# Adaptive-norm block with gated linear recurrence and 4-bit-weight gated feed-forward

A Trainium2 kernel in raw Bass, and a series of changes to it. Each change is traced through the code, then its result is given.

The kernel works on tiles of 512 tokens, each split into four subtiles of 128 rows, and runs a prologue followed by one step per tile. The prologue turns the 4-bit packed weights into pairs of float32r tensors (`W1`/`W2`, `V1`/`V2`), computes the modulation vectors and does the gated attention part of the first batch. A step computes the feed-forward of tile n in NCH chunks and interleaves the normalisation and gating of tile n + TPB and the scan of tile n + 1. Sync moves the data, with scratch tensors in DRAM between phases; PE does the products and transposes, the scalar engine the sigmoids, splits and Squares, the vector engine the products and scans, and pool the residual parts `W2`, `V2` and `H2`, the reciprocal roots and the final add. Counting semaphores order the engines, and those named in `STARTED` begin at START = 1.

## The inputs

The reference program's inputs, by name, type and shape:

~~~text
L0_attn_u: float32 [4, 2048, 512]
L0_attn_a: float32 [512]
L0_attn_b: float32 [512]
L0_attn_c: float32 [512]
L0_attn_d: float32 [512]
L0_attn_gate_w: float32 [512, 512]
L0_attn_gate_b: float32 [512]
L0_attn_d_lr_u: float32 [512, 4]
L0_attn_d_lr_v: float32 [4, 512]
L0_ffn_gate_up_packed: int32 [2816, 64]
L0_ffn_gate_up_scales: float16 [4, 2816]
L0_ffn_down_packed: int32 [512, 176]
L0_ffn_down_scales: float16 [11, 512]
L0_c: float32 [4, 512]
L0_wmod: float32 [512, 3072]
~~~

## The kernel

This version passes the check below. Parts that the changes do not touch are left out, as marked.

~~~python
import numpy as np
import concourse.bass as bass
from concourse import mybir
from contextlib import ExitStack
F32 = mybir.dt.float32
F32R = mybir.dt.float32r
F16 = mybir.dt.float16
I32 = mybir.dt.int32
ALU = mybir.AluOpType
ACT = mybir.ActivationFunctionType
P = 128
def adaln_block_kernel(nc, u, a, b, c, d, gate_w, gate_b, d_lr_u, d_lr_v,
                       gu_packed, gu_scales, dn_packed, dn_scales, cond, wmod, out):
    NB, T, D = u.shape
    HID = gu_packed.shape[0] // 2
    RANK = d_lr_u.shape[1]
    NMOD = wmod.shape[1] // D
    TOK = 512
    NSUB = TOK // P
    TPB = T // TOK
    DC = D // P
    NCH = HID // P
    WPG = P // 8
    SHIFT_UP = 2.0 ** 14
    LN_EPS = 1e-5
    RMS_EPS = 1e-6
    SA, CA, GA, SB, CB, GB = range(6)
    xv = u.rearrange("b (j s p) d -> (b j) s p d", p=P, s=NSUB)
    ov = out.rearrange("b (j s p) d -> (b j) s p d", p=P, s=NSUB)
    ug_dram = nc.dram_tensor("ug_scratch", [NB * TPB, P, DC, TOK], F32).ap()
    xn_dram = nc.dram_tensor("xnew_scratch", [NB * TPB, NSUB, P, D], F32).ap()
    gb_dram = nc.dram_tensor("gb_scratch", [NB, D], F32).ap()
    with ExitStack() as ctx:
        def sb(name, shape, dt, scope=ctx):
            return scope.enter_context(nc.sbuf_tensor(name, shape, dt))
        def pb(name):
            return ctx.enter_context(nc.psum_tensor(name, [P, 512], F32))
        def sem(name):
            return ctx.enter_context(nc.semaphore(name))
        W1 = sb("gu_w1", [P, DC, 2 * HID], F32R)
        W2 = sb("gu_w2", [P, DC, 2 * HID], F32R)
        WG = sb("gate_wT", [P, DC, D], F32)
        chan = sb("chan", [P, DC, TOK], F32)
        xa = sb("xa", [P, 2, D], F32)
        xb = sb("xb", [P, 2, D], F32)
        two = sb("two", [P, 2, D], F32)
        ugo = sb("ugo", [P, 2, TOK], F32)
        ident = sb("ident", [P, P], F32)
        vec = sb("vec", [P, 5, DC], F32)
# ... lines 50 to 63 left out
        rsP = sb("rsP", [P, 2, 2], F32)
        ssq = sb("ssq", [P, NSUB], F32)
        rms = sb("rms", [P, NSUB, 2], F32)
        consts = sb("consts", [P, 3], F32)
        k_pow = consts[:, 0:1]
        k_eps = consts[:, 1:3]
        vecs = sb("vecs", [P, 5, DC], F32)
        aa = vecs[:, 0, :]
        f0 = vecs[:, 1, :]
        bc_ = vecs[:, 2, :]
        dlr = vecs[:, 3, :]
        deff = vecs[:, 4, :]
        cT = sb("cT", [P, DC, NB], F32)
        crow, csig = xb[0:NB, 0, :], xb[0:NB, 1, :]
        gwr = chan
        with ExitStack() as early:
            wm = sb("wm", [P, 2, DC, D], F32, early)
            mrow = sb("mrow", [NB, NMOD * D], F32, early)
            mtmp = sb("mtmp", [NB, D], F32, early)
        V1 = sb("dn_w1", [P, NCH, D], F32R)
        V2 = sb("dn_w2", [P, NCH, D], F32R)
        with ExitStack() as early:
            gpk = sb("gu_words", [P, 2 * NCH, D // 8], I32, early)
            dpk = sb("dn_words", [P, DC, HID // 8], I32, early)
            scl = sb("scales", [P, 2, 2 * HID], F16, early)
            raw = sb("raw", [P, 2, 512], F32, early)
            nib = sb("nib", [P, 2 * HID], I32, early)
            ident16 = sb("ident16", [P, P], F16, early)
        X1 = sb("ffn_x1", [P, DC, TOK], F32R)
        X2 = sb("ffn_x2", [P, DC, TOK], F32R)
        S = sb("silu_up", [P, 2, TOK], F32)
        H1 = sb("h1", [P, 2, TOK], F32R)
        H2 = sb("h2", [P, 2, TOK], F32R)
        ysc = sb("y_scaled", [P, 2, D], F32)
        gbB = sb("gb_rows", [P, D], F32)
        yo = [ugo[:, 0, :], ugo[:, 1, :], ysc[:, 0, :], ysc[:, 1, :]]
        fin = [xb[:, 0, :], xb[:, 1, :], two[:, 0, :], two[:, 1, :]]
        bank = [pb("bank0"), pb("bank1")]
        gps = pb("gate_ps")
        ups = pb("up_ps")
        yps = [pb(f"y_ps{s}") for s in range(NSUB)]
        dq_banks = [ups] + yps
        NDQ = len(dq_banks)
        modps = gps
        S_ = {n: sem(n) for n in """
            cond_in vec_in lr_in gw_in gpk_in dpk_in ident_ok const_ok
            csig_ok silu_ok cT_mm cT_ok mod_mm mod_row modt_mm modt_ok mod_fix gb_saved
            gw_mm gw_ok gw_dve vec_tanh vec_fix
            dq_mm dq_top dq_nib dq_raw dq_w1 dq_w2
            a_stat a_mv a_eps a_rstd a_norm xT_mm hT_ok modA_ok gate_mm gate_sig ug_done
            um_done lr_mm lr_prod lr_sum d_eff d_tmp coef_ok
            p_first p_scan carry_ok p_mul yT_ok yT_mm x_new p_stat p_mv p_eps p_rstd p_norm hT2_mm modP_ok x_next
            x1_ok x2_ok g_mm u_mm sig_ok gs_ok h_ok h1_ok h2_ok d_mm
            y_mm sq_ok rms_a rms_ok y_used out_ok gb_in
        """.split()}
        wm_in = [sem(f"wm_in{i}") for i in range(2)]
        scl_in = [sem(f"scl_in{i}") for i in range(2)]
        xa_in = [sem(f"xa_in{i}") for i in range(2)]
        xb_in = [sem(f"xb_in{i}") for i in range(2)]
        fin_in = [sem(f"fin_in{i}") for i in range(NSUB)]
        ug_out = [sem(f"ug_out{i}") for i in range(2)]
        ug_in = sem("ug_in")
        xn_out = [sem(f"xn_out{i}") for i in range(2)]
        y_out = [sem(f"y_out{i}") for i in range(NSUB)]
        START = 1
        STARTED = {"dve": [S_[k] for k in ("gs_ok", "h_ok", "y_used")],
                   "pool": [S_[k] for k in ("out_ok", "h2_ok")],
                   "pe": [S_[k] for k in ("y_mm", "d_mm")], "sp": y_out}
        GROUPS = [("gu", g, 1) for g in range(DC)] + [("dn", c_, min(4, NCH - c_)) for c_ in range(0, NCH, 4)]
        FIXES = 4
        UNITS = []
        for gi, (kind, c0, nc_) in enumerate(GROUPS):
            if kind == "gu":
                UNITS += [(gi, o, min(4, 2 * NCH - o), kind, c0, P * o) for o in range(0, 2 * NCH, 4)]
            else:
                UNITS += [(gi, c_, DC, kind, c0 + c_, 0) for c_ in range(nc_)]
        NU = len(UNITS)
        GROUP_END = [sum(1 for x in UNITS if x[0] <= gi) for gi in range(len(GROUPS))]
        def dq_blocks(uu):
            gi, b0, nb_, kind, ch, col = UNITS[uu]
            n_ = GROUPS[gi][2]
            v = nib[:, :].bitcast(F16)
            for i in range(nb_):
                blk = b0 + i if kind == "gu" else i * n_ + b0
                yield v[:, 2 * P * blk + 1:2 * P * (blk + 1):2]
        def dq_dst(uu, which):
            gi, b0, nb_, kind, ch, col = UNITS[uu]
            w = (W1, W2) if kind == "gu" else (V1, V2)
            return w[which][:, ch, col:col + P * nb_]
        MODS = [CA, SA, GA, GB, CB, SB]
        PROLOGUE = []
        todo = list(range(NU))
        def some(n_):
            return [("dq", todo.pop(0)) for _ in range(min(n_, len(todo)))]
# ... lines 158 to 173 left out
        MOD_T = [0, 1] + [x[1] for x in PROLOGUE if x[0] == "modT"]
        A_ORDER = [("xT", 0), ("xT", 1), ("xT", 2), ("xT", 3), ("gate", 0), ("gate", 1), ("gate", 2), ("gate", 3)]
        P_ORDER = [("yT", 0), ("yT", 1), ("yT", 2), ("hT2", 0), ("yT", 3), ("hT2", 1), ("hT2", 2), ("hT2", 3)]
# ... lines 177 to 188 left out
        class Banks:
            def __init__(self):
                self.hist = []
            def take(self, eng, piece, m=None, r=None, bt=None):
                if len(self.hist) >= 2:
                    freed(eng, *self.hist[-2])
                if piece[0] == "lr":
                    self.hist[-2] = (piece, m, r, bt)
                    return bank[0]
                self.hist.append((piece, m, r, bt))
                return bank[(len(self.hist) - 1) % 2]
        def bank_of(piece, j, with_a):
            order = {"xT": A_ORDER, "gate": A_ORDER, "lr": [piece]}.get(piece[0], P_ORDER)
            return bank[order.index(piece) % 2]
        block = ctx.enter_context(nc.Block())
        @block.sync
        def _(sp):
            for first in STARTED["sp"]:
                sp.sem_inc(first, START)
            wmv = wmod.rearrange("(k p) (i d) -> i p k d", p=P, d=D)
            def load_mod(t):
                if t >= 2:
                    sp.wait_ge(S_["mod_mm"], t - 1)
                sp.dma_start(wm[:, t % 2, :, :], wmv[MODS[t]]).then_inc(wm_in[t % 2], 16)
            def load_scales(gi):
                kind, c0, n_ = GROUPS[gi]
                if gi >= 2:
                    sp.wait_ge(S_["dq_raw"], GROUP_END[gi - 2])
                if kind == "gu":
                    src, size = gu_scales[c0:c0 + 1, :], 2 * HID
                else:
                    src, size = dn_scales[c0:c0 + n_, :].rearrange("g o -> (g o)").unsqueeze(0), n_ * D
                sp.dma_start(scl[:, gi % 2, 0:size], src.broadcast_to([P, size])).then_inc(scl_in[gi % 2], 16)
# ... lines 222 to 224 left out
            for s in range(2):
                sp.dma_start(xa[:, s, :], xv[0, s, :, :]).then_inc(xa_in[s], 16)
            sp.dma_start(gwr[:, :, :], gate_w.rearrange("(c p) d -> p c d", p=P)).then_inc(S_["gw_in"], 16)
            gsrc = gu_packed.rearrange("(c w j) k -> j w c k", w=WPG, j=8)
            for j in range(8):
# ... lines 230 to 241 left out
            def load_x_attn(m, s):
                if not (isinstance(m, int) and 4 * m + s < 2):
                    sp.wait_ge(S_["xT_mm"], 4 * m + s - 1)
                sp.dma_start(xa[:, s % 2, :], xv[m, s, :, :]).then_inc(xa_in[s % 2], 16)
            def store_ug(m, e):
                sp.wait_ge(S_["ug_done"], 4 * m + e + 1)
                sp.dma_start(ug_dram[m, :, e, :], ugo[:, e % 2, :]).then_inc(ug_out[e % 2], 16)
            def load_ug(r, m):
                if m is not None:
                    sp.wait_ge(S_["ug_done"], 4 * m + 4)
                else:
                    sp.wait_ge(S_["x2_ok"], 4 * r)
                for k in range(2):
                    sp.wait_ge(ug_out[k], 32 * r + 32)
                sp.dma_start(chan[:, :, :], ug_dram[r, :, :, :]).then_inc(ug_in, 16)
            def load_x_prep(r, s, first):
                if s < 2:
                    if not first:
                        sp.wait_ge(S_["p_norm"], 4 * r)
                        sp.wait_ge(y_out[s], START + 16 * r - 16)
                        sp.wait_ge(xn_out[s % 2], 32 * r)
                else:
                    sp.wait_ge(xn_out[s % 2], 32 * r + 16)
                    sp.wait_ge(S_["p_norm"], 4 * r + s - 1)
                sp.dma_start(xb[:, s % 2, :], xv[r, s, :, :]).then_inc(xb_in[s % 2], 16)
            def store_x_new(r, s):
                sp.wait_ge(S_["x_new"], 4 * r + s + 1)
                sp.dma_start(xn_dram[r, s, :, :], xb[:, s % 2, :]).then_inc(xn_out[s % 2], 16)
            def load_x_final(n, s, r):
                if r is not None and s < 2:
                    sp.wait_ge(S_["p_norm"], 4 * r + s + 3)
                    sp.wait_ge(xn_out[s % 2], 32 * r + 32)
                elif r is not None:
                    sp.wait_ge(S_["hT2_mm"], 4 * r + s + 1)
                else:
                    sp.wait_ge(y_out[s], START + 16 * n)
                    sp.wait_ge(xn_out[s % 2], 32 * n + 32)
                sp.dma_start(fin[s], xn_dram[n, s, :, :]).then_inc(fin_in[s], 16)
            def store_out(n, s):
                sp.wait_ge(S_["out_ok"], START + 4 * n + s + 1)
                sp.dma_start(ov[n, s, :, :], fin[s]).then_inc(y_out[s], 16)
            def prep(r, m, first=False):
                load_ug(r, m)
                load_x_prep(r, 0, first)
                load_x_prep(r, 1, first)
                for s in range(NSUB):
                    store_x_new(r, s)
                    if s < 2:
                        load_x_prep(r, s + 2, first)
            for item in PROLOGUE:
                kind, q = item[0], item[1]
                if kind == "norm" and item[2] == 1:
                    load_x_attn(q, 2)
                    load_x_attn(q, 3)
                    if q < TPB - 1:
                        pass
                if kind == "gate" and item[2] == 0 and q < TPB - 1:
                    load_x_attn(q + 1, 0)
                    load_x_attn(q + 1, 1)
                if kind == "mod" and q < NMOD - 1:
                    load_mod(q + 1)
                if kind == "modT" and q == 4:
                    sp.wait_ge(S_["mod_fix"], 2 * FIXES)
                    sp.dma_start(gb_dram, mrow[:, GB * D:(GB + 1) * D]).then_inc(S_["gb_saved"], 16)
                if kind == "gate":
                    store_ug(q, item[2])
                if kind == "dq" and UNITS[q][1] == 0 and UNITS[q][0] + 1 < len(GROUPS) and UNITS[q][0] >= 1:
                    load_scales(UNITS[q][0] + 1)
                if kind == "sum":
                    load_x_prep(0, 0, True)
                    load_x_prep(0, 1, True)
                    load_ug(0, TPB - 1)
            for s in range(NSUB):
                store_x_new(0, s)
                if s < 2:
                    load_x_prep(0, s + 2, True)
            def step(n, j, with_a, with_p):
                m, r = n + TPB, n + 1
                if j == 0:
                    if not isinstance(n, int) or n > 0:
                        sp.wait_ge(S_["out_ok"], START + 4 * n)
                    sp.wait_ge(S_["dq_w2"], NU)
                    sp.wait_ge(S_["gb_saved"], 16)
                    bt = n // TPB if isinstance(n, int) else (n_batch[0])
                    sp.dma_start(gbB[:, :], gb_dram[bt:bt + 1, :].broadcast_to([P, D]) if isinstance(bt, int)
                                 else gb_dram[bass.ds(bt, 1), :].broadcast_to([P, D])).then_inc(S_["gb_in"], 16)
                if with_a:
                    for s in range(NSUB):
                        load_x_attn(m, s)
                    for e in range(DC):
                        store_ug(m, e)
                if with_p:
                    prep(r, m if with_a else None, first=False)
                for s in range(NSUB):
                    load_x_final(n, s, r if with_p else None)
                for s in range(NSUB):
                    store_out(n, s)
            n_batch = [None]
            with sp.Fori(0, NB - 1) as bt:
                n_batch[0] = bt
                for j in range(TPB):
                    step(TPB * bt + j, j, True, True)
            for j in range(TPB):
                step(TPB * (NB - 1) + j, j, False, j < TPB - 1)
            for s in range(NSUB):
                sp.wait_ge(y_out[s], START + 16 * NB * TPB)
            sp.wait_ge(S_["gb_saved"], 16)
            for k in range(2):
                sp.wait_ge(xn_out[k], 32 * NB * TPB)
                sp.wait_ge(ug_out[k], 32 * NB * TPB)
        @block.gpsimd
        def _(pool):
            for first in STARTED["pool"]:
                pool.sem_inc(first, START)
            nc.gpsimd.memset(ident[:, :], 0.0).then_inc(S_["const_ok"], 1)
            nc.gpsimd.memset(k_pow[:, :], -0.5).then_inc(S_["const_ok"], 1)
            nc.gpsimd.memset(k_eps[:, 0:1], LN_EPS).then_inc(S_["const_ok"], 1)
            nc.gpsimd.memset(k_eps[:, 1:2], RMS_EPS * SHIFT_UP ** -2).then_inc(S_["const_ok"], 1)
            pool.wait_ge(S_["const_ok"], 4)
            nc.gpsimd.affine_select(out=ident[:, :], in_=ident[:, :], compare_op=ALU.not_equal, fill=1.0,
                                    base=0, pattern=[[-1, P]], channel_multiplier=1).then_inc(S_["ident_ok"], 1)
            pool.wait_ge(S_["ident_ok"], 1)
            nc.gpsimd.tensor_copy(ident16[:, :], ident[:, :]).then_inc(S_["ident_ok"], 1)
            def rstd(mv, rs, s, got, mid, done, idx):
                pool.wait_ge(S_[got], idx + 1)
                nc.gpsimd.tensor_tensor(rs[:, s % 2, 0:1], mv[:, s % 2, 1:2], k_eps[:, 0:1],
                                        ALU.add).then_inc(S_[mid], 1)
                pool.wait_ge(S_[mid], idx + 1)
                nc.gpsimd.tensor_tensor(rs[:, s % 2, 1:2], rs[:, s % 2, 0:1], k_pow[:, :],
                                        ALU.pow).then_inc(S_[done], 1)
            def rstd_a(m, s):
                rstd(mvA, rsA, s, "a_mv", "a_eps", "a_rstd", 4 * m + s)
            def rstd_p(r, s):
                rstd(mvP, rsP, s, "p_mv", "p_eps", "p_rstd", 4 * r + s)
            def final(n):
                for s in range(NSUB):
                    pool.wait_ge(S_["sq_ok"], 4 * n + s + 1)
                    nc.gpsimd.tensor_tensor(rms[:, s, 0:1], ssq[:, s:s + 1], k_eps[:, 1:2],
                                            ALU.add).then_inc(S_["rms_a"], 1)
                    pool.wait_ge(S_["rms_a"], 4 * n + s + 1)
                    nc.gpsimd.tensor_tensor(rms[:, s, 1:2], rms[:, s, 0:1], k_pow[:, :],
                                            ALU.pow).then_inc(S_["rms_ok"], 1)
            def dq_low(uu):
                pool.wait_ge(S_["dq_w1"], uu + 1)
                nc.gpsimd.tensor_tensor(dq_dst(uu, 1), raw[:, uu % 2, 0:P * UNITS[uu][2]], dq_dst(uu, 0).bitcast(F32),
                                        ALU.subtract).then_inc(S_["dq_w2"], 1)
            def chunk_h2(n, i):
                q = NCH * n + i
                pool.wait_ge(S_["h1_ok"], q + 1)
                nc.gpsimd.tensor_tensor(H2[:, i % 2, :], S[:, i % 2, :], H1[:, i % 2, :].bitcast(F32),
                                        ALU.subtract).then_inc(S_["h2_ok"], 1)
            rstd_a(0, 0)
            rstd_a(0, 1)
            for item in PROLOGUE:
                kind, q = item[0], item[1]
                if kind == "norm":
                    rstd_a(q, 2 * item[2])
                    rstd_a(q, 2 * item[2] + 1)
                if kind == "dq":
                    dq_low(q)
                if kind == "yT":
                    rstd_p(0, q)
            def step(n, with_a, with_p):
                for i in range(NCH):
                    chunk_h2(n, i)
                    if with_a and i in (0, 1):
                        rstd_a(n + TPB, 2 * i)
                        rstd_a(n + TPB, 2 * i + 1)
                    if with_p:
                        for s in {7: (0, 1), 8: (2,), 9: (3,)}.get(i, ()):
                            rstd_p(n + 1, s)
                final(n)
                for s in range(NSUB):
                    pool.wait_ge(fin_in[s], 16 * n + 16)
                    pool.wait_ge(S_["y_used"], START + 4 * n + s + 1)
                    nc.gpsimd.tensor_tensor(fin[s], yo[s], fin[s], ALU.add).then_inc(S_["out_ok"], 1)
            with pool.Fori(0, NB - 1) as bt:
                for j in range(TPB):
                    step(TPB * bt + j, True, True)
            for j in range(TPB):
                step(TPB * (NB - 1) + j, False, j < TPB - 1)
        @block.scalar
        def _(act):
            def batch_cols(dst, rows, bt, done):
                for i, row in enumerate(rows):
                    src = modT[:, bass.ds(bt, 1), row, :] if not isinstance(bt, int) else modT[:, bt:bt + 1, row, :]
                    ins = nc.scalar.activation(dst[:, i:i + 1, :], src, ACT.Copy)
                ins.then_inc(S_[done], 1)
                act.wait_ge(S_[done], bt + 1)
            def x_evac(m, s, j, first_piece_wait):
                if j == 0 and s == 0:
                    batch_cols(modA, (SA, CA), bt_of(m), "modA_ok")
                act.wait_ge(S_["xT_mm"], 4 * m + s + 1)
                if s == 0 and first_piece_wait is not None:
                    act.wait_ge(S_["x2_ok"], first_piece_wait)
                if s == 0 and isinstance(m, int) and m in range(1, TPB):
                    act.wait_ge(S_["ug_done"], 4 * m)
                src = bank_of(("xT", s), j, True)
                for c_ in range(DC):
                    ins = nc.scalar.activation(chan[:, c_, P * s:P * (s + 1)], src[:, P * c_:P * (c_ + 1)],
                                               ACT.Identity, bias=modA[:, 0, c_:c_ + 1], scale=modA[:, 1, c_:c_ + 1])
                ins.then_inc(S_["hT_ok"], 1)
            def gate_sig(m, e):
                act.wait_ge(S_["gate_mm"], 4 * m + e + 1)
                if e < 2:
                    if isinstance(m, int):
                        if m:
                            act.wait_ge(S_["ug_done"], 4 * m + e - 1)
                    else:
                        act.wait_ge(y_out[2 + e], START + 16 * (m - TPB))
                        act.wait_ge(S_["hT2_mm"], 4 * (m - TPB) + 4)
                else:
# ... lines 454 to 456 left out
            def h_evac(r, s, j_r, ffn_before):
                if j_r == 0 and s == 0:
                    batch_cols(modP, (SB, CB), bt_of(r), "modP_ok")
                act.wait_ge(S_["hT2_mm"], 4 * r + s + 1)
                src = bank_of(("hT2", s), 0, True)
                for c_ in range(DC):
                    ins = nc.scalar.activation(chan[:, c_, P * s:P * (s + 1)], src[:, P * c_:P * (c_ + 1)],
                                               ACT.Identity, bias=modP[:, 0, c_:c_ + 1], scale=modP[:, 1, c_:c_ + 1])
                ins.then_inc(S_["x_next"], 1)
            def split_x(r, c_, ffn_before):
                if c_ == 0:
                    act.wait_ge(S_["x_next"], 4 * r + 4)
                    if ffn_before:
                        act.wait_ge(S_["u_mm"], NCH * r)
                nc.scalar.activation(X1[:, c_, :], chan[:, c_, :], ACT.Copy).then_inc(S_["x1_ok"], 1)
            def chunk_sig(n, i):
                q = NCH * n + i
                act.wait_ge(S_["g_mm"], q + 1)
                act.wait_ge(S_["h2_ok"], START + (q - 1 if i else q))
                if i == 1 and not (isinstance(n, int) and n == 0):
                    act.wait_ge(S_["sq_ok"], 4 * n)
                nc.scalar.activation(S[:, i % 2, :], gps[:, :], ACT.Sigmoid, scale=SHIFT_UP).then_inc(S_["sig_ok"], 1)
            def chunk_h1(n, i):
                q = NCH * n + i
                act.wait_ge(S_["h_ok"], START + q + 1)
                if i == 0:
                    act.wait_ge(S_["y_mm"], START + 4 * n)
                else:
                    act.wait_ge(S_["d_mm"], START + (NCH - 1) * n + i - 1)
                nc.scalar.activation(H1[:, i % 2, :], S[:, i % 2, :], ACT.Copy).then_inc(S_["h1_ok"], 1)
            def final(n):
                act.wait_ge(S_["h2_ok"], START + NCH * n + NCH - 1)
                for s in range(NSUB):
                    act.wait_ge(S_["y_mm"], START + 4 * n + s + 1)
                    if s:
                        act.wait_ge(S_["sq_ok"], 4 * n + s)
                    nc.scalar.activation(S[:, 1, :], yps[s][:, :], ACT.Square, scale=float(D) ** -0.5,
                                         accum_out=ssq[:, s:s + 1]).then_inc(S_["sq_ok"], 1)
            cur = {}
            def bt_of(t):
                return t // TPB if isinstance(t, int) else cur["bt"] + 1
            act.wait_ge(S_["cond_in"], 16)
            nc.scalar.activation(csig, crow, ACT.Sigmoid).then_inc(S_["csig_ok"], 1)
            act.wait_ge(S_["cT_mm"], 1)
            nc.scalar.activation(cT[:, :, :], bank[0][:, 0:DC * NB].rearrange("p (c b) -> p c b", b=NB),
                                 ACT.Copy).then_inc(S_["cT_ok"], 1)
            def mod(t):
                i = MODS[t]
                act.wait_ge(S_["mod_mm"], t + 1)
                dst, src = mrow[:, D * i:D * (i + 1)], modps[0:NB, :]
                if i in (SB, CB):
                    dst = dst.rearrange("b (c j w) -> b c w j", j=8, w=WPG)
                    src = src.rearrange("b (c w j) -> b c w j", j=8, w=WPG)
                nc.scalar.activation(dst, src, ACT.Identity,
                                     bias=1.0 if i in (CA, CB) else 0.0).then_inc(S_["mod_row"], 1)
            def mod_T(t):
                act.wait_ge(S_["modt_mm"], MOD_T.index(t) + 1)
                nc.scalar.activation(modT[:, :, MODS[t], :],
                                     modps[:, 0:DC * NB].rearrange("p (c b) -> p b c", b=NB),
                                     ACT.Copy).then_inc(S_["modt_ok"], 1)
            def dq(uu):
                if uu == GROUP_END[DC - 1]:
                    act.wait_ge(S_["gb_saved"], 16)
                act.wait_ge(S_["dq_raw"], uu + 1)
                nc.scalar.activation(dq_dst(uu, 0), raw[:, uu % 2, 0:P * UNITS[uu][2]],
                                     ACT.Copy).then_inc(S_["dq_w1"], 1)
# ... lines 523 to 549 left out
            for c_ in range(DC):
                split_x(0, c_, False)
            def step(n, j, with_a, with_p):
                m, r = n + TPB, n + 1
                for i in range(NCH):
                    chunk_sig(n, i)
                    chunk_h1(n, i)
                    if with_a:
                        if i in (1, 2):
                            for s in (2 * i - 2, 2 * i - 1):
                                x_evac(m, s, j, 4 * n + 4)
                        if i in (3, 4):
                            for e in (2 * i - 6, 2 * i - 5):
                                gate_sig(m, e)
                    if with_p:
                        for s in {8: (0,), 9: (1,), 10: (2, 3)}.get(i, ()):
                            h_evac(r, s, (j + 1) % TPB, True)
                if with_p:
                    for c_ in range(DC):
                        split_x(r, c_, True)
                final(n)
# ... lines 571 to 577 left out
        def _(dve):
            for first in STARTED["dve"]:
                dve.sem_inc(first, START)
            def norm_rows(m, h):
                s0 = 2 * h
# ... lines 583 to 595 left out
            def norm_a(m, s):
                k = 4 * m + s
                dve.wait_ge(S_["a_rstd"], k + 1)
                nc.vector.tensor_scalar(xa[:, s % 2, :], xa[:, s % 2, :], mvA[:, s % 2, 0:1], rsA[:, s % 2, 1:2],
                                        ALU.subtract, ALU.mult).then_inc(S_["a_norm"], 1)
            def gated(m, e, j):
                k = 4 * m + e
                dve.wait_ge(S_["gate_sig"], k + 1)
                if e < 2:
                    if not (isinstance(m, int) and m == 0):
                        dve.wait_ge(ug_out[e % 2], 32 * m)
                    if not isinstance(m, int):
                        dve.wait_ge(S_["out_ok"], START + 4 * (m - TPB))
                else:
                    dve.wait_ge(ug_out[e % 2], 32 * m + 16)
                nc.vector.scalar_tensor_tensor(out=ugo[:, e % 2, :], in0=chan[:, e, :], scalar=1.0,
                                               in1=two[:, e % 2, :], op0=ALU.mult, op1=ALU.mult,
                                               accum_out=usum[:, e, j:j + 1]).then_inc(S_["ug_done"], 1)
            def u_total(bt, m):
                dve.wait_ge(S_["ug_done"], 4 * m + 4)
                nc.vector.reduce_sum(umean[:, :], usum[:, :, :], mybir.AxisListType.X).then_inc(S_["um_done"], 1)
            def new_coef(bt):
# ... lines 618 to 624 left out
                nc.vector.scalar_tensor_tensor(out=deff[:, :], in0=dlr[:, :],
                                               scalar=1.0 / (T * max(1.0, float(RANK))), in1=vec[:, 3, :],
                                               op0=ALU.mult, op1=ALU.add).then_inc(S_["d_eff"], 1)
                ga = modT[:, bt, GA, :] if isinstance(bt, int) else \
                    modT[:, bass.ds(bt, 1), GA, :].rearrange("p o c -> p (o c)")
                nc.vector.tensor_tensor(coef[:, 0, :], bc_[:, :], ga, ALU.mult).then_inc(S_["d_tmp"], 1)
                dve.wait_ge(S_["d_eff"], bt + 1)
                nc.vector.tensor_tensor(coef[:, 1, :], deff[:, :], ga, ALU.mult).then_inc(S_["coef_ok"], 1)
            def scan(r, e, j):
# ... lines 634 to 639 left out
                if e < 2:
                    if not (isinstance(r, int) and r == 0):
                        dve.wait_ge(S_["hT2_mm"], 4 * r)
                        dve.wait_ge(y_out[2 + e], START + 16 * (r - 1))
                    dve.wait_ge(S_["ug_done"], scan_floor(r, e))
                else:
                    dve.wait_ge(S_["yT_ok"], k - 1)
                st = two[:, e % 2, :]
                if j == 0:
                    bt = bt_of(r)
                    nc.vector.tensor_tensor(st[:, 0:1], chan[:, e, 0:1], f0[:, e:e + 1],
                                            ALU.mult).then_inc(S_["p_first"], 1)
                    dve.wait_ge(S_["p_first"], 4 * bt + e + 1)
                    nc.vector.tensor_tensor_scan(st[:, 1:TOK], aa[:, e:e + 1].broadcast_to([P, TOK - 1]),
                                                 chan[:, e, 1:TOK], st[:, 0:1], ALU.mult, ALU.add
                                                 ).then_inc(S_["p_scan"], 1)
                else:
                    dve.wait_ge(S_["carry_ok"], 4 * (r - 1) + e + 1)
                    nc.vector.tensor_tensor_scan(st, aa[:, e:e + 1].broadcast_to([P, TOK]), chan[:, e, :],
                                                 carry[:, e:e + 1], ALU.mult, ALU.add).then_inc(S_["p_scan"], 1)
                dve.wait_ge(S_["p_scan"], k + 1)
                nc.vector.tensor_copy(carry[:, e:e + 1], st[:, TOK - 1:TOK]).then_inc(S_["carry_ok"], 1)
                nc.vector.tensor_scalar(chan[:, e, :], chan[:, e, :], coef[:, 1, e:e + 1], None,
                                        ALU.mult).then_inc(S_["p_mul"], 1)
# ... lines 664 to 667 left out
            def scan_floor(r, e):
                if isinstance(r, int):
                    return 4 * min(r + TPB, NB * TPB) if r else 4 * TPB
                return 4 * (r + TPB)
# ... lines 672 to 686 left out
            def aggr_p(r, s):
                nc.vector.bn_aggr(mvP[:, s % 2, :], stat[:, 2 + s % 2, :]).then_inc(S_["p_mv"], 1)
# ... lines 689 to 703 left out
            def split_x(r, c_):
                dve.wait_ge(S_["x1_ok"], 4 * r + c_ + 1)
                nc.vector.tensor_tensor(X2[:, c_, :], chan[:, c_, :], X1[:, c_, :].bitcast(F32),
                                        ALU.subtract).then_inc(S_["x2_ok"], 1)
            def chunk_h(n, i):
# ... lines 709 to 713 left out
                dve.wait_ge(S_["u_mm"], q + 1)
                dve.wait_ge(S_["gs_ok"], START + q + 1)
                nc.vector.scalar_tensor_tensor(out=s_, in0=ups[:, :], scalar=SHIFT_UP, in1=s_,
                                               op0=ALU.mult, op1=ALU.mult).then_inc(S_["h_ok"], 1)
            def final(n, bt):
                for s in range(NSUB):
                    if s == 0:
                        dve.wait_ge(S_["gb_in"], 16 * bt + 16)
                        dve.wait_ge(S_["out_ok"], START + 4 * n)
                    if s < 2:
                        done = min(n + 1 + TPB, NB * TPB) if isinstance(n, int) else n + 1 + TPB
                        dve.wait_ge(ug_out[s], 32 * done)
                    dve.wait_ge(S_["rms_ok"], 4 * n + s + 1)
                    nc.vector.scalar_tensor_tensor(out=yo[s], in0=yps[s][:, :], scalar=rms[:, s, 1:2],
                                                   in1=gbB[:, :], op0=ALU.mult, op1=ALU.mult
                                                   ).then_inc(S_["y_used"], 1)
            cur = {}
            def bt_of(t):
                return t // TPB if isinstance(t, int) else cur["bt_" + str(cur["which"])]
# ... lines 733 to 821 left out
            for c_ in range(DC):
                split_x(0, c_)
            def step(n, j, bt, with_a, with_p):
                m, r = n + TPB, n + 1
                cur["bt_p"] = bt + 1 if j == TPB - 1 else bt
                for i in range(NCH):
                    chunk_h(n, i)
                    if with_a:
                        if i in (0, 1):
                            norm_rows(m, i)
                        if i in (3, 4):
                            for e in (2 * i - 6, 2 * i - 5):
                                gated(m, e, j)
                        if i == 4 and j == TPB - 1:
                            u_total(bt + 1, m)
                        if i == 5 and j == TPB - 1:
                            new_coef(bt + 1)
                    if with_p:
                        turns = {5: (0,), 6: (1, 2, 3)} if j == TPB - 1 else {5: (0, 1), 6: (2, 3)}
                        for e in turns.get(i, ()):
                            scan(r, e, (j + 1) % TPB)
                        if i == 7:
                            add_x(r, 0)
                            add_x(r, 1, after=0)
                            norm_p(r, 0, after=1)
                        if i == 8:
                            add_x(r, 2)
                            norm_p(r, 1, after=2)
                        if i == 9:
                            add_x(r, 3)
                            norm_p(r, 2, after=3)
                            norm_p(r, 3)
                if with_p:
                    for c_ in range(DC):
                        split_x(r, c_)
                final(n, bt)
# ... lines 858 to 863 left out
        def _(pe):
            for first in STARTED["pe"]:
                pe.sem_inc(first, START)
            def attn_T(bk, m, s):
                dst = bk.take(pe, ("xT", s), m=m)
                pe.wait_ge(S_["a_norm"], 4 * m + s + 1)
                for c_ in range(DC):
                    ins = nc.tensor.transpose(dst[:, P * c_:P * (c_ + 1)], xa[:, s % 2, P * c_:P * (c_ + 1)], ident[:, :])
                ins.then_inc(S_["xT_mm"], 1)
            def gate(bk, m, e):
                dst = bk.take(pe, ("gate", e), m=m)
                pe.wait_ge(S_["hT_ok"], 4 * m + 4)
                for k in range(DC):
                    ins = nc.tensor.matmul(dst[:, :], WG[:, k, P * e:P * (e + 1)], chan[:, k, :],
                                           start=(k == 0), stop=(k == DC - 1))
                ins.then_inc(S_["gate_mm"], 1)
            def low_rank(bk, bt):
                dst = bk.take(pe, ("lr", 0), bt=bt)
                pe.wait_ge(S_["um_done"], bt + 1)
                for k in range(DC):
                    ins = nc.tensor.matmul(dst[:, 0:RANK], umean[:, k:k + 1].broadcast_to([P, P]), lru[:, k, :],
                                           start=(k == 0), stop=(k == DC - 1))
                ins.then_inc(S_["lr_mm"], 1)
            def y_T(bk, r, s):
                dst = bk.take(pe, ("yT", s), r=r)
                pe.wait_ge(S_["yT_ok"], 4 * r + 4)
                for e in range(DC):
                    ins = nc.tensor.transpose(dst[:, P * e:P * (e + 1)], chan[:, e, P * s:P * (s + 1)], ident[:, :])
                ins.then_inc(S_["yT_mm"], 1)
            def h_T(bk, r, s):
                dst = bk.take(pe, ("hT2", s), r=r)
                pe.wait_ge(S_["p_norm"], 4 * r + s + 1)
                for c_ in range(DC):
                    ins = nc.tensor.transpose(dst[:, P * c_:P * (c_ + 1)], two[:, s % 2, P * c_:P * (c_ + 1)], ident[:, :])
                ins.then_inc(S_["hT2_mm"], 1)
            def piece(bk, p, n, bt):
# ... lines 900 to 908 left out
                else:
                    h_T(bk, n + 1, s)
            def project(dst, col, n, first, done):
                for k in range(DC):
                    if first:
# ... lines 914 to 923 left out
            def down(n, i):
                q = NCH * n + i
                pe.wait_ge(S_["h1_ok"], q + 1)
                if i == 0:
                    pe.wait_ge(S_["y_used"], START + 4 * n)
                for s in range(NSUB):
                    for v in (V1, V2):
                        nc.tensor.matmul(yps[s][:, :], H1[:, i % 2, P * s:P * (s + 1)], v[:, i, :],
                                         start=(i == 0 and v is V1), stop=False)
                pe.wait_ge(S_["h2_ok"], START + q + 1)
                for s in range(NSUB):
                    ins = nc.tensor.matmul(yps[s][:, :], H2[:, i % 2, P * s:P * (s + 1)], V1[:, i, :],
                                           start=False, stop=(i == NCH - 1))
                    if i == NCH - 1:
                        ins.then_inc(S_["y_mm"], 1)
                if i < NCH - 1:
                    ins.then_inc(S_["d_mm"], 1)
            pe.wait_ge(S_["ident_ok"], 2)
            pe.wait_ge(S_["silu_ok"], 1)
# ... lines 943 to 957 left out
            def mod_T(t):
                i = MODS[t]
                pe.wait_ge(S_["mod_row"], t + 1)
                if i == GA:
                    pe.wait_ge(S_["mod_fix"], FIXES)
                for c_ in range(DC):
                    ins = nc.tensor.transpose(modps[:, NB * c_:NB * (c_ + 1)],
                                              mrow[:, D * i + P * c_:D * i + P * (c_ + 1)], ident[0:NB, 0:NB])
                ins.then_inc(S_["modt_mm"], 1)
# ... lines 967 to 1010 left out
            SLOT = {1: [("xT", 0), ("xT", 1)], 2: [("xT", 2), ("xT", 3)], 3: [("gate", 0), ("gate", 1)],
                    4: [("gate", 2), ("gate", 3)], 5: [("lr", 0)],
                    7: [("yT", 0), ("yT", 1)], 8: [("yT", 2), ("hT2", 0)], 9: [("yT", 3), ("hT2", 1)],
                    10: [("hT2", 2), ("hT2", 3)]}
            def wanted(p, j, with_a, with_p):
                kind = p[0]
                if kind in ("xT", "gate"):
                    return with_a
                if kind == "lr":
                    return with_a and j == TPB - 1
                return with_p
            def step(bk, n, j, bt, with_a, with_p):
                for i in range(NCH):
                    q = NCH * n + i
                    pe.wait_ge(S_["gs_ok"], START + q)
                    project(gps, P * i, n, i == 0, "g_mm")
                    pe.wait_ge(S_["h_ok"], START + q)
                    project(ups, HID + P * i, n, i == 0, "u_mm")
                    ps = [p for p in SLOT.get(i, []) if wanted(p, j, with_a, with_p)]
                    for p in ps[:1]:
                        piece(bk, p, n, bt)
                    if i:
                        down(n, i - 1)
                    for p in ps[1:]:
                        piece(bk, p, n, bt)
                down(n, NCH - 1)
# ... lines 1037 to 1044 left out
_INS = ['L0_attn_u', 'L0_attn_a', 'L0_attn_b', 'L0_attn_c', 'L0_attn_d', 'L0_attn_gate_w', 'L0_attn_gate_b',
        'L0_attn_d_lr_u', 'L0_attn_d_lr_v', 'L0_ffn_gate_up_packed', 'L0_ffn_gate_up_scales',
        'L0_ffn_down_packed', 'L0_ffn_down_scales', 'L0_c', 'L0_wmod']
def kernel(**inputs):
# ... lines 1049 to 1054 left out
    for name in _INS:
        a = _np.ascontiguousarray(inputs[name])
        arrays[f"in_{name}_dram"] = a
        args.append(nc.dram_tensor(f"in_{name}_dram", a.shape, _mybir.dt.from_np(a.dtype), kind="ExternalInput").ap())
    shape = tuple(inputs['L0_attn_u'].shape)
    args.append(nc.dram_tensor("out_0_dram", shape, _mybir.dt.from_np(_np.dtype('float32')), kind="ExternalOutput").ap())
# ... lines 1061 to 1064 left out
~~~

## The check

Each version is built for the chip and then run in the instruction-level simulator with its race detector on. The run must end, and the outputs must be finite and agree with the reference within bounds. A version can fail by a data race (a PSUM bank conflict among them), a semaphore race, a deadlock, NaN or inf, wrong values, a read of memory that it has not written, or a refusal by the build. The simulator fills memory that was never written with NaN and refuses most reads of bytes that still belong to an earlier tile.

## Change 1, to the kernel above

~~~diff
--- before.py
+++ after.py
@@ -310,7 +310,6 @@
                 if kind == "sum":
                     load_x_prep(0, 0, True)
                     load_x_prep(0, 1, True)
-                    load_ug(0, TPB - 1)
             for s in range(NSUB):
                 store_x_new(0, s)
                 if s < 2:
@@ -328,14 +327,18 @@
                 if with_a:
                     for s in range(NSUB):
                         load_x_attn(m, s)
+                        if s == 1 and j:
+                            for s_out in range(NSUB):
+                                store_out(n - 1, s_out)
                     for e in range(DC):
                         store_ug(m, e)
                 if with_p:
                     prep(r, m if with_a else None, first=False)
                 for s in range(NSUB):
                     load_x_final(n, s, r if with_p else None)
-                for s in range(NSUB):
-                    store_out(n, s)
+                if not with_a or j == TPB - 1:
+                    for s in range(NSUB):
+                        store_out(n, s)
             n_batch = [None]
             with sp.Fori(0, NB - 1) as bt:
                 n_batch[0] = bt
@@ -375,7 +378,7 @@
                 rstd(mvP, rsP, s, "p_mv", "p_eps", "p_rstd", 4 * r + s)
             def final(n):
                 for s in range(NSUB):
-                    pool.wait_ge(S_["sq_ok"], 4 * n + s + 1)
+                    pool.wait_ge(S_["sq_ok"], START + 4 * n + s + 1)
                     nc.gpsimd.tensor_tensor(rms[:, s, 0:1], ssq[:, s:s + 1], k_eps[:, 1:2],
                                             ALU.add).then_inc(S_["rms_a"], 1)
                     pool.wait_ge(S_["rms_a"], 4 * n + s + 1)
@@ -390,8 +393,8 @@
                 pool.wait_ge(S_["h1_ok"], q + 1)
                 nc.gpsimd.tensor_tensor(H2[:, i % 2, :], S[:, i % 2, :], H1[:, i % 2, :].bitcast(F32),
                                         ALU.subtract).then_inc(S_["h2_ok"], 1)
-            rstd_a(0, 0)
-            rstd_a(0, 1)
+            for s in range(NSUB):
+                rstd_a(0, s)
             for item in PROLOGUE:
                 kind, q = item[0], item[1]
                 if kind == "norm":
~~~

The change drops the prologue's load_ug(0, TPB - 1), moves store_out(n - 1, ...) into the next step's load_x_attn loop, adds START to the pool's sq_ok wait, and calls rstd_a(0, s) for all four subtiles before PROLOGUE. Two things are to be checked: whether chan receives ug_dram[0] and ug_in its matching count before the first scan, and whether increments of sq_ok reach every value that the pool's final awaits.

`load_ug(0, TPB - 1)` was the call that copied `ug_dram[0]` into `chan`; `prep` calls `load_ug` with r = n + 1, so from 1 up. `sq_ok` has no entry in `STARTED` and gains four Squares a step, while pool's `final(0)` awaits 1 + 0 + 3 + 1 = 5. Both are faults, but the first scan sits behind `ug_done` at 4 * TPB, and `final` sits behind pool's whole prologue.

Pool meets a third fault earlier. Up-front calls used to cover s = 0 and 1; subtiles 2 and 3 of tile 0 belong to its `norm` item with item[2] == 1, where sync also issues `load_x_attn(q, 2)`. Now `rstd_a(0, 2)` and `rstd_a(0, 3)` run up front and again at that item.

The first pass takes `a_eps` from 0 to 4. The repeated add for s = 2 writes `rsA[:, 0, 0:1]`, and its pow waits for idx + 1 = 3, a value already supplied by the first pass's add. That wait does not cover the repeated write, so the pow reads `rsA` unordered behind it. Later `a_rstd` waits are met two increments early as well.

Verdict: it fails with a data race.

Result: the version failed with a data race.

~~~text
RaceCondition: Single-core race (core 0)
READ(rsA) without proper synchronization with prior op WRITE(rsA) which is Pool instruction #22, but this READ is only synchronized with Pool instructions through #18.
Prior Instruction I-962 :  PL TensorTensor wait:S[a_mv]>=3 out=[dt.float32@rsA_set:[[4, 128], [1, 1]]] in=[dt.float32@mvA_set+1:[[4, 128], [1, 1]], dt.float32@consts_set+1:[[3, 128], [1, 1]]] op=AluOpType.add  update:S[a_eps]++1
Current Instruction I-964 :  PL TensorTensor wait:S[a_eps]>=3 out=[dt.float32@rsA_set+1:[[4, 128], [1, 1]]] in=[dt.float32@rsA_set:[[4, 128], [1, 1]], dt.float32@consts_set:[[3, 128], [1, 1]]] op=AluOpType.pow  update:S[a_rstd]++1
~~~

## Change 2, to the kernel above

~~~diff
--- before.py
+++ after.py
@@ -257,8 +257,8 @@
             def load_x_prep(r, s, first):
                 if s < 2:
                     if not first:
+                        sp.wait_ge(y_out[s], START + 16 * r - 16)
                         sp.wait_ge(S_["p_norm"], 4 * r)
-                        sp.wait_ge(y_out[s], START + 16 * r - 16)
                         sp.wait_ge(xn_out[s % 2], 32 * r)
                 else:
                     sp.wait_ge(xn_out[s % 2], 32 * r + 16)
@@ -473,8 +473,6 @@
                 q = NCH * n + i
                 act.wait_ge(S_["g_mm"], q + 1)
                 act.wait_ge(S_["h2_ok"], START + (q - 1 if i else q))
-                if i == 1 and not (isinstance(n, int) and n == 0):
-                    act.wait_ge(S_["sq_ok"], 4 * n)
                 nc.scalar.activation(S[:, i % 2, :], gps[:, :], ACT.Sigmoid, scale=SHIFT_UP).then_inc(S_["sig_ok"], 1)
             def chunk_h1(n, i):
                 q = NCH * n + i
~~~

The change swaps the y_out and p_norm waits in load_x_prep and removes the sq_ok wait that chunk_sig made at i == 1. Two things are to be checked: whether p_norm, y_out and xn_out all reach their counts before load_x_prep's DMA overwrites xb, and whether the remaining waits on g_mm and h2_ok order the previous step's last Square into S[:, 1, :] before chunk_sig writes it.

In `load_x_prep` the three waits stand together on the sync queue with nothing issued between them, so either order demands the same conditions. For s < 2, `p_norm` at 4 * r counts four subtiles of every earlier tile, `y_out[s]` at START + 16 * r - 16 counts the stores of steps 0 to r - 2, and `xn_out[s % 2]` at 32 * r counts two stores of 16 per earlier tile. The Trainium skill's page on DMA bandwidth and descriptors says a wait happens on the issuing sequencer before dispatch, so the load into `xb` follows all three.

At i == 1 the `h2_ok` wait asks for START + NCH * n, pieces that pool finishes before its `final(n - 1)`; that does not cover the Squares. The scalar queue, however, has already passed `chunk_h1(n, 0)`, which awaits `h_ok` at START + NCH * n + 1. The vector engine's `chunk_h(n, 0)` supplies it, behind `final(n - 1)` and its `rms_ok` wait at 4 * n. Pool reaches that count only after awaiting `sq_ok` at 4 * n. All four Squares are complete before `S[:, 1, :]` is rewritten.

Verdict: it passes the check.

Result: the version passed the check.

## Change 3, to the kernel above

~~~diff
--- before.py
+++ after.py
@@ -128,7 +128,7 @@
         START = 1
         STARTED = {"dve": [S_[k] for k in ("gs_ok", "h_ok", "y_used")],
                    "pool": [S_[k] for k in ("out_ok", "h2_ok")],
-                   "pe": [S_[k] for k in ("y_mm", "d_mm")], "sp": y_out}
+                   "pe": [S_[k] for k in ("y_mm", "d_mm")], "sp": y_out, "act": [S_["sq_ok"]]}
         GROUPS = [("gu", g, 1) for g in range(DC)] + [("dn", c_, min(4, NCH - c_)) for c_ in range(0, NCH, 4)]
         FIXES = 4
         UNITS = []
@@ -375,7 +375,7 @@
                 rstd(mvP, rsP, s, "p_mv", "p_eps", "p_rstd", 4 * r + s)
             def final(n):
                 for s in range(NSUB):
-                    pool.wait_ge(S_["sq_ok"], 4 * n + s + 1)
+                    pool.wait_ge(S_["sq_ok"], START + 4 * n + s + 1)
                     nc.gpsimd.tensor_tensor(rms[:, s, 0:1], ssq[:, s:s + 1], k_eps[:, 1:2],
                                             ALU.add).then_inc(S_["rms_a"], 1)
                     pool.wait_ge(S_["rms_a"], 4 * n + s + 1)
@@ -422,6 +422,8 @@
                 step(TPB * (NB - 1) + j, False, j < TPB - 1)
         @block.scalar
         def _(act):
+            for first in STARTED["act"]:
+                act.sem_inc(first, START)
             def batch_cols(dst, rows, bt, done):
                 for i, row in enumerate(rows):
                     src = modT[:, bass.ds(bt, 1), row, :] if not isinstance(bt, int) else modT[:, bt:bt + 1, row, :]
@@ -489,7 +491,7 @@
                 for s in range(NSUB):
                     act.wait_ge(S_["y_mm"], START + 4 * n + s + 1)
                     if s:
-                        act.wait_ge(S_["sq_ok"], 4 * n + s)
+                        act.wait_ge(S_["sq_ok"], START + 4 * n + s)
                     nc.scalar.activation(S[:, 1, :], yps[s][:, :], ACT.Square, scale=float(D) ** -0.5,
                                          accum_out=ssq[:, s:s + 1]).then_inc(S_["sq_ok"], 1)
             cur = {}
~~~

The change starts sq_ok at START by a sem_inc on the scalar engine and adds START to the sq_ok waits in both final functions, while chunk_sig's wait stays at 4 * n. Two things are to be checked: whether the pool's final reads each ssq column only after its Square has completed, and whether every earlier Square into S[:, 1, :] has completed before chunk_sig writes there at i == 1.

The scalar block issues `act.sem_inc(first, START)` once and each Square adds one, so Square s of step n carries `sq_ok` to START + 4 * n + s + 1. Pool's `final` awaits exactly that before reading `ssq[:, s:s + 1]`. Square s + 1 of the same step is itself held at the same count, and the next step's Squares come behind the `h_ok` chain below, so no later Square can stand in for Square s. The Trainium skill's PSUM page says an increment attached to an engine instruction fires on its completion, so the column is finished when it is read.

`chunk_sig` at i == 1 awaits 4 * n = START + 4 * (n - 1) + 3, which the third Square of step n - 1 supplies; the fourth is not covered there. Before that, the scalar queue passes `chunk_h1(n, 0)`, which awaits `h_ok` at START + NCH * n + 1 from the vector engine's `chunk_h(n, 0)`. That instruction follows `final(n - 1)`, which awaits `rms_ok` at 4 * n. Pool raises `rms_ok` so far only after `sq_ok` reaches START + 4 * n, the fourth Square. The write to `S[:, 1, :]` follows all four.

Verdict: it passes the check.

Result: the version passed the check.
